# Second layer norm statistics split between Vector and GpSimd, and reordering of the y transposes, exp(k) transposes and Vector stages within a step

A Trainium2 kernel in raw Bass, reviewed for correctness before it was run.

## The reference

~~~python
import numpy as np
import jax
import jax.numpy as jnp
def _softmax(x, axis=-1):
    return jax.nn.softmax(x, axis=axis)
def _gelu(x):
    return jax.nn.gelu(x, approximate=True)
def _silu(x):
    return jax.nn.silu(x)
def _sigmoid(x):
    return jax.nn.sigmoid(x)
def _layernorm(x, axis=-1, eps=1e-05):
    m = jnp.mean(x, axis=axis, keepdims=True)
    v = jnp.var(x, axis=axis, keepdims=True)
    return (x - m) / jnp.sqrt(v + eps)
def _scatter_add(tgt, idx, src, axis=0):
    return tgt.at[idx].add(src)
def _segment_sum(src, seg, n):
    return jax.ops.segment_sum(src, seg, n)
kernel_name = 'mk_cond_seq_d1_seqx_r4_61c717'
def setup_inputs(seed: int=0):
    np.random.seed(seed)
    _w = jnp.asarray
    def _rec_inputs():
        import jax
        import jax.numpy as jnp
        _rk = jax.random.key(seed)
        x = 7.22e-05 + 1 * jax.random.normal(jax.random.fold_in(_rk, 1), (128, 64, 256), jnp.float32)
        _lenS = 64 - jax.random.randint(jax.random.fold_in(_rk, 7), (128,), 0, max(1, 64 // 4) + 1, jnp.int32)
        _lenS2 = 64 - jax.random.randint(jax.random.fold_in(_rk, 8), (128,), 0, max(1, 64 // 4) + 1, jnp.int32)
        cond_2048 = 0.00782532 + 1.00527 * jax.random.normal(jax.random.fold_in(_rk, 11), (128, 512), jnp.float32)
        _validS = jnp.arange(64)[None, :] < _lenS[:, None]
        _validS2 = jnp.arange(64)[None, :] < _lenS2[:, None]
        _causal = jnp.tril(jnp.ones((64, 64), dtype=bool))
        mask_BxSx1_fk1 = jnp.where(jnp.ones((128, 64, 1), dtype=bool), 1.0, 0.0).astype(jnp.float32)
        return (x, cond_2048, mask_BxSx1_fk1)
    x, cond_2048, mask_BxSx1_fk1 = _rec_inputs()
    def _L0_cond_setup():
        import jax, jax.numpy as jnp
        import numpy as np
        B, T, D, H, TE = (4, 512, 256, 8, 512)
        EPS = 1e-05
        def _ln(x, w, b):
            m = jnp.mean(x, axis=-1, keepdims=True)
            v = jnp.mean((x - m) ** 2, axis=-1, keepdims=True)
            return (x - m) * jax.lax.rsqrt(v + EPS) * w + b
        key = jax.random.key(seed)
        ks = jax.random.split(key, 16)
        s = 0.02
        inp = {'x': jax.random.normal(ks[0], (B, T, D), jnp.float32), 'emb': jax.random.normal(ks[1], (B, TE), jnp.float32), 'src_mask': (jax.random.uniform(ks[2], (B, T, 1)) > 0.2).astype(jnp.float32), 'num_head': H, 'ln_w': jnp.ones((D,), jnp.float32), 'ln_b': jnp.zeros((D,), jnp.float32), 'Wq': jax.random.normal(ks[3], (D, D), jnp.float32) * s, 'bq': jnp.zeros((D,), jnp.float32), 'Wk': jax.random.normal(ks[4], (D, D), jnp.float32) * s, 'bk': jnp.zeros((D,), jnp.float32), 'Wv': jax.random.normal(ks[5], (D, D), jnp.float32) * s, 'bv': jnp.zeros((D,), jnp.float32), 'W_emb': jax.random.normal(ks[6], (TE, 2 * D), jnp.float32) * s, 'b_emb': jnp.zeros((2 * D,), jnp.float32), 'ln2_w': jnp.ones((D,), jnp.float32), 'ln2_b': jnp.zeros((D,), jnp.float32), 'W_out': jax.random.normal(ks[7], (D, D), jnp.float32) * s, 'b_out': jnp.zeros((D,), jnp.float32)}
        return inp
    _L0_cond_all = _L0_cond_setup()
    _L0_cond_in = {k: v for k, v in _L0_cond_all.items() if k in ('ln_w', 'ln_b', 'Wq', 'bq', 'Wk', 'bk', 'Wv', 'bv', 'W_emb', 'b_emb', 'ln2_w', 'ln2_b', 'W_out', 'b_out')}
    del _L0_cond_all
    return {'x': x, 'cond_2048': cond_2048, 'mask_BxSx1_fk1': mask_BxSx1_fk1, 'L0_cond_ln_w': _L0_cond_in['ln_w'], 'L0_cond_ln_b': _L0_cond_in['ln_b'], 'L0_cond_Wq': _L0_cond_in['Wq'], 'L0_cond_bq': _L0_cond_in['bq'], 'L0_cond_Wk': _L0_cond_in['Wk'], 'L0_cond_bk': _L0_cond_in['bk'], 'L0_cond_Wv': _L0_cond_in['Wv'], 'L0_cond_bv': _L0_cond_in['bv'], 'L0_cond_W_emb': _L0_cond_in['W_emb'], 'L0_cond_b_emb': _L0_cond_in['b_emb'], 'L0_cond_ln2_w': _L0_cond_in['ln2_w'], 'L0_cond_ln2_b': _L0_cond_in['ln2_b'], 'L0_cond_W_out': _L0_cond_in['W_out'], 'L0_cond_b_out': _L0_cond_in['b_out']}
def reference(x, cond_2048, mask_BxSx1_fk1, L0_cond_ln_w, L0_cond_ln_b, L0_cond_Wq, L0_cond_bq, L0_cond_Wk, L0_cond_bk, L0_cond_Wv, L0_cond_bv, L0_cond_W_emb, L0_cond_b_emb, L0_cond_ln2_w, L0_cond_ln2_b, L0_cond_W_out, L0_cond_b_out):
    import jax
    import jax.numpy as jnp
    def _L0_cond_ref(x, emb, src_mask, num_head, ln_w, ln_b, Wq, bq, Wk, bk, Wv, bv, W_emb, b_emb, ln2_w, ln2_b, W_out, b_out):
        import jax, jax.numpy as jnp
        import numpy as np
        B, T, D, H, TE = (4, 512, 256, 8, 512)
        EPS = 1e-05
        def _ln(x, w, b):
            m = jnp.mean(x, axis=-1, keepdims=True)
            v = jnp.mean((x - m) ** 2, axis=-1, keepdims=True)
            return (x - m) * jax.lax.rsqrt(v + EPS) * w + b
        b, t, d = x.shape
        h = num_head
        dh = d // h
        xn = _ln(x, ln_w, ln_b)
        q = xn @ Wq + bq
        k = xn @ Wk + bk + (1.0 - src_mask) * -1000000.0
        q = jax.nn.softmax(q.reshape(b, t, h, dh), axis=-1)
        k = jax.nn.softmax(k.reshape(b, t, h, dh), axis=1)
        v = ((xn @ Wv + bv) * src_mask).reshape(b, t, h, dh)
        att = jnp.einsum('bnhd,bnhl->bhdl', k, v)
        y = jnp.einsum('bnhd,bhdl->bnhl', q, att).reshape(b, t, d)
        emb_out = (jax.nn.silu(emb) @ W_emb + b_emb)[:, None, :]
        scale, shift = jnp.split(emb_out, 2, axis=2)
        hh = _ln(y, ln2_w, ln2_b) * (1.0 + scale) + shift
        hh = jax.nn.silu(hh) @ W_out + b_out
        return x + hh
    x = _L0_cond_ref(x, cond_2048, mask_BxSx1_fk1, 8, L0_cond_ln_w, L0_cond_ln_b, L0_cond_Wq, L0_cond_bq, L0_cond_Wk, L0_cond_bk, L0_cond_Wv, L0_cond_bv, L0_cond_W_emb, L0_cond_b_emb, L0_cond_ln2_w, L0_cond_ln2_b, L0_cond_W_out, L0_cond_b_out)
    return x
_drawn_inputs = setup_inputs
def setup_inputs(seed=0):
    import zlib
    import numpy as np
    out = dict(_drawn_inputs(seed))
    spreads = {'L0_cond_ln_w': (1.0, 0.6),
     'L0_cond_ln_b': (0.0, 0.1),
     'L0_cond_bq': (0.0, 0.8),
     'L0_cond_bk': (0.0, 0.8),
     'L0_cond_bv': (0.0, 0.1),
     'L0_cond_b_emb': (0.0, 0.1),
     'L0_cond_ln2_w': (1.0, 0.2),
     'L0_cond_ln2_b': (0.0, 0.464),
     'L0_cond_b_out': (0.0, 0.1)}
    factors = {'L0_cond_Wq': 8.0, 'L0_cond_Wk': 8.0}
    for name, (base, spread) in spreads.items():
        noise = np.random.default_rng([zlib.crc32(name.encode()), seed]).standard_normal(out[name].shape)
        drawn = base * np.exp(spread * noise) if base else spread * noise
        out[name] = jnp.asarray(drawn.astype(out[name].dtype))
    for name, factor in factors.items():
        out[name] = (out[name] * factor).astype(out[name].dtype)
    return out
~~~

## The kernel before

This version passed the check below.

~~~python
import numpy as np
import concourse.bass as bass
from concourse import mybir
from contextlib import ExitStack
def build_layer(nc, x, cond_t, mask_cols, mask_rows, ln_w, ln_b, wq, bq, wk, bk, wv, bv, w_emb, b_emb,
                ln2_w, ln2_b, w_out, b_out, out):
    fp32 = mybir.dt.float32
    f32r = mybir.dt.float32r
    ALU = mybir.AluOpType
    ACT = mybir.ActivationFunctionType
    AX = mybir.AxisListType
    P = 128
    ROWS, D = x.shape
    BATCH, SEQ = mask_rows.shape
    HEADS = 8
    DH = D // HEADS
    C = D // P
    HC = HEADS // C
    GT = 512
    G = ROWS // GT
    T = GT // P
    GB = GT // SEQ
    E = cond_t.shape[0]
    EC = E // P
    AW = DH + 1
    EPS = 1e-5
    ctx = ExitStack()
    with ctx:
        def sb(name, shape, dt=fp32):
            return ctx.enter_context(nc.sbuf_tensor(name, shape, dt))
        def sem(name):
            return ctx.enter_context(nc.semaphore(name))
        x_all = sb("x_all", [P, G, T * D])
        w_qv_hi = sb("w_qv_hi", [P, C, 2 * D], f32r)
        w_qv_lo = sb("w_qv_lo", [P, C, 2 * D], f32r)
        w_k_hi = sb("w_k_hi", [P, C, D], f32r)
        w_k_lo = sb("w_k_lo", [P, C, D], f32r)
        w_o_hi = sb("w_o_hi", [P, C, D], f32r)
        w_o_lo = sb("w_o_lo", [P, C, D], f32r)
        bo_all = sb("bo_all", [P, D])
        ident = sb("ident", [P, P])
        mod_scale = sb("mod_scale", [P, C, BATCH])
        mod_shift = sb("mod_shift", [P, C, BATCH])
        mask_c = sb("mask_c", [P, ROWS // P])
        n_row = sb("n_row", [2, ROWS], f32r)
        ones2 = sb("ones2", [2, P], f32r)
        neg_half = sb("neg_half", [P, T])
        emb = sb("emb", [P, 2 * C, BATCH])
        lnw = sb("lnw", [P, C])
        lnb = sb("lnb", [P, C])
        ln2w = sb("ln2w", [P, C])
        ln2b = sb("ln2b", [P, C])
        b_e = sb("b_e", [P, 2 * C])
        brow = sb("brow", [1, 3 * D])
        fold = sb("fold", [P, C, P])
        inv_row = sb("inv_row", [1, P])
        mask_r = sb("mask_r", [P, SEQ])
        n_hi = sb("n_hi", [P, SEQ], f32r)
        n_lo = sb("n_lo", [P, SEQ], f32r)
        xstat = sb("xstat", [P, T, 6])
        xmv = sb("xmv", [P, T, 2])
        xr = sb("xr", [P, 4, T])
        xhat = sb("xhat", [P, 2, T, D])
        xt_hi = sb("xt_hi", [P, C, GT], f32r)
        xt_lo = sb("xt_lo", [P, C, GT], f32r)
        kmax = sb("kmax", [P, C, GB])
        k_t = sb("k_t", [P, 2, C, GT])
        qmax = sb("qmax", [P, T, HEADS])
        q_s = sb("q_s", [P, 2, T, D])
        v_s = sb("v_s", [P, 2, T, HEADS, AW])
        e_k = sb("e_k", [P, T, D])
        kv = sb("kv", [P, GB, C, HC * AW])
        rk = sb("rk", [P, 2, GB // 2, C])
        q_t = sb("q_t", [P, C, GT])
        rq = sb("rq", [P, T, HEADS])
        y_s = sb("y_s", [P, T, D])
        ystat = sb("ystat", [P, T, 6])
        ymv = sb("ymv", [P, T, 2])
        yr = sb("yr", [P, 4, T])
        z_s = sb("z_s", [P, C, GT])
        th = sb("th", [P, C, GT])
        h_s = sb("h_s", [P, C, GT])
        h_hi = sb("h_hi", [P, C, GT], f32r)
        h_lo = sb("h_lo", [P, C, GT], f32r)
        w_qv = q_t
        w_o = y_s[:, 0:C, :]
        w_k = y_s[:, C:2 * C, :]
        w_e = k_t[:, :, :, :].rearrange("p a c n -> p (a c) n")
        cond = th[:, 0, :].rearrange("p (c b) -> p c b", c=EC)
        tanh_c = th[:, 1, :].rearrange("p (c b) -> p c b", c=EC)
        def bank(name):
            return ctx.enter_context(nc.psum_tensor(name, [P, 512], fp32))
        bt = [bank("bt0"), bank("bt1")]
        be = [bank("be0"), bank("be1")]
        bk_ = [bank("bk0"), bank("bk1")]
        bv_ = [bank("bv0"), bank("bv1")]
        bqv = bv_ + bk_
        w_in = sem("w_in")
        m_in = sem("m_in")
        c_in = sem("c_in")
        n_rows_in = sem("n_rows_in")
        x_in = [sem("x_in0"), sem("x_in1")]
        stored = sem("stored")
        pool_init = sem("pool_init")
        id_zero = sem("id_zero")
        fold_ready = sem("fold_ready")
        beta_done = sem("beta_done")
        tanh_c_ready = sem("tanh_c_ready")
        silu_c_ready = sem("silu_c_ready")
        emb_done = sem("emb_done")
        n_ready = sem("n_ready")
        setup_v = sem("setup_v")
        weights_ready = sem("weights_ready")
        mod_ready = sem("mod_ready")
        xstat_d = sem("xstat_d")
        xmv_d = sem("xmv_d")
        xr_d = sem("xr_d")
        xhat_d = sem("xhat_d")
        xt_d = sem("xt_d")
        hi_d = sem("hi_d")
        lo_d = sem("lo_d")
        k_d = sem("k_d")
        kmax_d = sem("kmax_d")
        ksub_d = sem("ksub_d")
        kexp_d = sem("kexp_d")
        qv_d = sem("qv_d")
        v_d = sem("v_d")
        qmax_d = sem("qmax_d")
        qsub_d = sem("qsub_d")
        qexp_d = sem("qexp_d")
        ekt_d = sem("ekt_d")
        ek_d = sem("ek_d")
        att_d = sem("att_d")
        rk_d = sem("rk_d")
        kv_d = sem("kv_d")
        eqt_d = sem("eqt_d")
        qt_d = sem("qt_d")
        y_d = sem("y_d")
        rq_d = sem("rq_d")
        ys_d = sem("ys_d")
        ystat_d = sem("ystat_d")
        ymv_d = sem("ymv_d")
        yr_d = sem("yr_d")
        yhat_d = sem("yhat_d")
        yhat_a_d = sem("yhat_a_d")
        yt_d = sem("yt_d")
        zs_d = sem("zs_d")
        z_d = sem("z_d")
        th_d = sem("th_d")
        h_d = sem("h_d")
        hhi_d = sem("hhi_d")
        hlo_d = sem("hlo_d")
        xb_d = sem("xb_d")
        o_d = sem("o_d")
        res_d = sem("res_d")
        block = ctx.enter_context(nc.Block())
        def wait(eng, s, n):
            if isinstance(n, int) and n <= 0:
                return
            eng.wait_ge(s, n)
        def wait_apart(eng, s, n):
            wait(eng, s, n)
            if not isinstance(n, int):
                eng.nop(nofuse=True)
        def steps(eng, body):
            def at(i):
                body(i, i % 2, i + 1 < G, 0 <= i < G, 0 <= i - 1 < G, 0 <= i - 2 < G)
            for i in (-1, 0, 1, 2):
                at(i)
            with eng.Fori(1, G // 2 - 1) as turn:
                body(2 * turn + 1, 1, True, True, True, True)
                body(2 * turn + 2, 0, True, True, True, True)
            for i in range(G - 1, G + 2):
                at(i)
        x_h = x.rearrange("(g t p) d -> g p t d", t=T, p=P)
        o_h = out.rearrange("(g t p) d -> g p t d", t=T, p=P)
        def group_of(tensor, g):
            return tensor[:, g:g + 1, :] if isinstance(g, int) else tensor[:, bass.ds(g, 1), :]
        def span(g, n):
            return slice(g * n, g * n + n) if isinstance(g, int) else bass.ds(g * n, n)
        @block.sync
        def _(sp):
            def load_x(g, parity):
                sp.dma_start(group_of(x_all, g).rearrange("p g (t d) -> p (g t) d", t=T),
                             x_h[span(g, 1)].rearrange("g p t d -> p (g t) d")).then_inc(x_in[parity], 16)
            load_x(0, 0)
            sp.dma_start(w_qv[:, :, 0:D], wq.rearrange("(c p) n -> p c n", p=P)).then_inc(w_in, 16)
            sp.dma_start(w_qv[:, :, D:2 * D], wv.rearrange("(c p) n -> p c n", p=P)).then_inc(w_in, 16)
            sp.dma_start(w_k, wk.rearrange("(c p) n -> p c n", p=P)).then_inc(w_in, 16)
            load_x(1, 1)
            sp.dma_start(w_o, w_out.rearrange("(c p) n -> p c n", p=P)).then_inc(w_in, 16)
            sp.dma_start(bo_all[:, :], b_out[None, :].broadcast_to([P, D])).then_inc(w_in, 16)
            def store(g):
                wait(sp, res_d, 2 * g + 2)
                sp.dma_start(o_h[span(g, 1)].rearrange("g p t d -> p (g t) d"),
                             group_of(x_all, g).rearrange("p g (t d) -> p (g t) d", t=T)).then_inc(stored, 16)
            def body(i, par, N, F, B, O):
                if N and not (isinstance(i, int) and i < 1):
                    wait(sp, xstat_d, 4 * i)
                    load_x(i + 1, 1 - par)
                if O and not (isinstance(i, int) and i < 3):
                    store(i - 3)
            steps(sp, body)
            store(G - 1)
            sp.wait_ge(stored, 16 * G)
        @block.gpsimd
        def _(pool):
            for dst, src in ((lnw, ln_w), (lnb, ln_b), (ln2w, ln2_w), (ln2b, ln2_b), (b_e, b_emb)):
                pool.dma_start(dst[:, :], src).then_inc(m_in, 16)
            pool.dma_start(brow[:, 0:D], bq[None, :]).then_inc(m_in, 16)
            pool.dma_start(brow[:, D:2 * D], bv[None, :]).then_inc(m_in, 16)
            pool.dma_start(brow[:, 2 * D:3 * D], bk[None, :]).then_inc(m_in, 16)
            pool.dma_start(mask_c[:, :], mask_cols).then_inc(m_in, 16)
            pool.dma_start(mask_r[:, :], mask_rows).then_inc(m_in, 16)
            pool.memset(ident[:, :], 0.0).then_inc(id_zero, 1)
            pool.memset(neg_half[:, :], -0.5).then_inc(pool_init, 1)
            pool.wait_ge(id_zero, 1)
            pool.affine_select(out=ident[:, :], in_=ident[:, :], compare_op=ALU.not_equal, fill=1.0, base=0,
                               pattern=[[-1, P]], channel_multiplier=1).then_inc(pool_init, 1)
            pool.memset(inv_row[:, :], 1.0 / D).then_inc(pool_init, 1)
            pool.memset(ones2[:, :].bitcast(fp32), 1.0).then_inc(pool_init, 1)
            pool.memset(v_s[:, :, :, :, DH:AW], 1.0).then_inc(pool_init, 1)
            pool.memset(kv[:, :, :, :], 0.0).then_inc(pool_init, 1)
            def body(i, par, N, F, B, O):
                if O:
                    g = i - 2
                    if isinstance(g, int) and g == 0:
                        pool.wait_ge(mod_ready, C)
                    for c in range(C):
                        wait(pool, zs_d, 2 * g + c + 1)
                        nc.gpsimd.tensor_tensor(
                            z_s[:, c, :].rearrange("p (b s) -> p b s", s=SEQ),
                            z_s[:, c, :].rearrange("p (b s) -> p b s", s=SEQ),
                            mod_shift[:, c, span(g, GB)].unsqueeze(2).broadcast_to([P, GB, SEQ]),
                            ALU.add).then_inc(z_d, 1)
                if N:
                    g = i + 1
                    if isinstance(g, int) and g == 0:
                        pool.wait_ge(pool_init, 1)
                    wait(pool, xhat_d, 4 * g)
                    wait_apart(pool, xmv_d, 4 * g + 4)
                    nc.gpsimd.tensor_scalar(xr[:, 0, :], xmv[:, :, 1], 1.0, EPS, ALU.mult, ALU.add).then_inc(xr_d, 1)
                    wait(pool, xr_d, 4 * g + 1)
                    nc.gpsimd.tensor_tensor(xr[:, 1, :], xr[:, 0, :], neg_half[:, :], ALU.pow).then_inc(xr_d, 1)
                    wait(pool, xr_d, 4 * g + 2)
                    nc.gpsimd.tensor_tensor(xr[:, 2, :], xmv[:, :, 0], xr[:, 1, :], ALU.mult).then_inc(xr_d, 1)
                    wait_apart(pool, xr_d, 4 * g + 3)
                    nc.gpsimd.tensor_scalar(xr[:, 3, :], xr[:, 2, :], -1.0, 1.0, ALU.mult, ALU.add).then_inc(xr_d, 1)
                if F:
                    g = i
                    if isinstance(g, int) and g == 0:
                        pool.wait_ge(w_in, 80)
                    wait(pool, xhat_d, 4 * g + 4)
                    xg = group_of(x_all, g).rearrange("p g (t d) -> p (g t) d", t=T)
                    nc.gpsimd.tensor_tensor(xg, xg, bo_all[:, :].unsqueeze(1).broadcast_to([P, T, D]),
                                            ALU.add).then_inc(xb_d, 1)
                if O:
                    g = i - 2
                    for c in range(C):
                        wait(pool, hhi_d, 2 * g + c + 1)
                        wait(pool, o_d, 2 * g)
                        nc.gpsimd.tensor_tensor(h_lo[:, c, :], h_s[:, c, :], h_hi[:, c, :].bitcast(fp32),
                                                ALU.subtract).then_inc(hlo_d, 1)
                if B:
                    g = i - 1
                    wait(pool, yhat_d, 2 * g)
                    wait(pool, yhat_a_d, 2 * g)
                    wait_apart(pool, ymv_d, 4 * g + 4)
                    nc.gpsimd.tensor_scalar(yr[:, 0, :], ymv[:, :, 1], 1.0, EPS, ALU.mult, ALU.add).then_inc(yr_d, 1)
                    wait(pool, yr_d, 4 * g + 1)
                    nc.gpsimd.tensor_tensor(yr[:, 1, :], yr[:, 0, :], neg_half[:, :], ALU.pow).then_inc(yr_d, 1)
                    wait(pool, yr_d, 4 * g + 2)
                    nc.gpsimd.tensor_tensor(yr[:, 2, :], ymv[:, :, 0], yr[:, 1, :], ALU.mult).then_inc(yr_d, 1)
                    wait_apart(pool, yr_d, 4 * g + 3)
                    nc.gpsimd.tensor_scalar(yr[:, 3, :], yr[:, 2, :], -1.0, 0.0, ALU.mult, ALU.add).then_inc(yr_d, 1)
                    wait_apart(pool, yr_d, 4 * g + 4)
                    for t in (0, 1):
                        nc.gpsimd.tensor_scalar(y_s[:, t, :], y_s[:, t, :], yr[:, 1, t:t + 1], yr[:, 3, t:t + 1],
                                                ALU.mult, ALU.add).then_inc(yhat_d, 1)
            steps(pool, body)
        @block.scalar
        def _(act):
            act.dma_start(cond[:, :, :], cond_t.rearrange("(c p) b -> p c b", p=P)).then_inc(c_in, 16)
            act.dma_start(w_e[:, :, :], w_emb.rearrange("(c p) n -> p c n", p=P)).then_inc(c_in, 16)
            act.wait_ge(c_in, 32)
            nc.scalar.activation(tanh_c[:, :, :], cond[:, :, :], ACT.Tanh, scale=0.5).then_inc(tanh_c_ready, 1)
            act.wait_ge(n_ready, 2)
            act.dma_start(n_row[0:1, :].bitcast(fp32).rearrange("o (b s) -> o b s", s=SEQ),
                          n_hi[:, :].bitcast(fp32)).then_inc(n_rows_in, 16)
            act.dma_start(n_row[1:2, :].bitcast(fp32).rearrange("o (b s) -> o b s", s=SEQ),
                          n_lo[:, :].bitcast(fp32)).then_inc(n_rows_in, 16)
            def v_tile(i, par, t):
                wait(act, qv_d, 4 * i + t + 1)
                if t == 0:
                    wait(act, att_d, i - 1)
                nc.scalar.activation(v_s[:, par, t, :, 0:DH],
                                     bqv[t][:, D:2 * D].rearrange("p (h d) -> p h d", d=DH), ACT.Copy,
                                     scale=mask_c[:, i * T + t:i * T + t + 1] if isinstance(i, int)
                                     else mask_c[:, bass.ds(i * T + t, 1)]).then_inc(v_d, 1)
            def kv_blocks(g, e):
                wait(act, rk_d, 2 * g + e + 1)
                if e == 0:
                    wait(act, y_d, 4 * g)
                for h in range(HC):
                    rows = slice(h * DH, h * DH + DH)
                    nc.scalar.activation(
                        kv[rows, e:GB:2, :, h * AW:h * AW + AW],
                        be[e][rows, 0:GB // 2 * C * AW].rearrange("p (b c n) -> p b c n", c=C, n=AW),
                        ACT.Copy).then_inc(kv_d, 1)
            def body(i, par, N, F, B, O):
                if F:
                    for c in range(C):
                        wait(act, xt_d, 2 * i + c + 1)
                        wait(act, qv_d, 4 * i)
                        nc.scalar.activation(xt_hi[:, c, :], bt[c][:, :], ACT.Copy).then_inc(hi_d, 1)
                if B:
                    g = i - 1
                    for e in range(2):
                        wait(act, ekt_d, 2 * g + e + 1)
                        wait(act, att_d, g)
                        nc.scalar.activation(e_k[:, 2 * e:2 * e + 2, :].rearrange("p t d -> p (t d)"), be[e][:, :],
                                             ACT.Copy).then_inc(ek_d, 1)
                if O:
                    g = i - 2
                    for c in range(C):
                        wait(act, z_d, 2 * g + c + 1)
                        wait(act, h_d, 2 * g)
                        nc.scalar.activation(th[:, c, :], z_s[:, c, :], ACT.Tanh, scale=0.5).then_inc(th_d, 1)
                if F:
                    for c in range(C):
                        wait(act, ksub_d, 2 * i + c + 1)
                        nc.scalar.activation(k_t[:, par, c, :], k_t[:, par, c, :], ACT.Exp).then_inc(kexp_d, 1)
                if B:
                    kv_blocks(i - 1, 0)
                    kv_blocks(i - 1, 1)
                if F:
                    v_tile(i, par, 0)
                    v_tile(i, par, 1)
                if O:
                    g = i - 2
                    for c in range(C):
                        wait(act, h_d, 2 * g + c + 1)
                        wait(act, o_d, 2 * g)
                        nc.scalar.activation(h_hi[:, c, :], h_s[:, c, :], ACT.Copy).then_inc(hhi_d, 1)
                if N:
                    g = i + 1
                    wait(act, xr_d, 4 * g + 4)
                    wait(act, xt_d, 2 * g - 2)
                    for t in range(T):
                        nc.scalar.activation(xhat[:, 1 - par, t, :],
                                             group_of(x_all, g)[:, :, t * D:t * D + D].rearrange("p g n -> p (g n)"),
                                             ACT.Identity, scale=xr[:, 1, t:t + 1],
                                             bias=xr[:, 3, t:t + 1]).then_inc(xhat_d, 1)
                if F:
                    v_tile(i, par, 2)
                    v_tile(i, par, 3)
                if B:
                    g = i - 1
                    wait(act, yr_d, 4 * g + 4)
                    for t in (2, 3):
                        nc.scalar.activation(y_s[:, t, :], y_s[:, t, :], ACT.Identity, scale=yr[:, 1, t:t + 1],
                                             bias=yr[:, 3, t:t + 1]).then_inc(yhat_a_d, 1)
                if F:
                    for e in range(2):
                        wait(act, qsub_d, 4 * i + 2 * e + 2)
                        q2 = q_s[:, par, 2 * e:2 * e + 2, :].rearrange("p t d -> p (t d)")
                        nc.scalar.activation(q2, q2, ACT.Exp).then_inc(qexp_d, 1)
            act.wait_ge(m_in, 160)
            steps(act, body)
        @block.vector
        def _(dve):
            done = [0]
            def link(ins):
                done[0] += 1
                ins.then_inc(setup_v, 1)
                dve.wait_ge(setup_v, done[0])
            def x_stats(g, parity):
                first = isinstance(g, int)
                wait(dve, x_in[parity], 16 * (g // 2 + 1) if first else 8 * (g - parity) + 16)
                wait(dve, xr_d, 4 * g)
                for t in range(T):
                    nc.vector.bn_stats(xstat[:, t, :], group_of(x_all, g)[:, :, t * D:t * D + D]
                                       .rearrange("p g n -> p (g n)")).then_inc(xstat_d, 1)
                for t in range(T):
                    wait_apart(dve, xstat_d, 4 * g + t + 1)
                    nc.vector.bn_aggr(xmv[:, t, :], xstat[:, t, :]).then_inc(xmv_d, 1)
            def setup():
                dve.wait_ge(m_in, 160)
                dve.wait_ge(pool_init, 6)
                link(nc.vector.tensor_tensor(lnb[:, :], lnb[:, :], lnw[:, :], ALU.subtract))
                link(nc.vector.memset(fold[:, :, :], 1.0))
                for c in range(C):
                    nc.vector.tensor_scalar(fold[:, c, :], fold[:, c, :], lnb[:, c:c + 1], 1.0 / D,
                                            ALU.mult, ALU.mult).then_inc(fold_ready, 1)
                link(nc.vector.tensor_scalar(mask_r[:, :], mask_r[:, :], -1.0, 1.0, ALU.mult, ALU.add))
                link(nc.vector.tensor_scalar(mask_r[:, :], mask_r[:, :], -1000000.0, None, ALU.mult))
                nc.vector.tensor_copy(n_hi[:, :], mask_r[:, :]).then_inc(n_ready, 1)
                dve.wait_ge(n_ready, 1)
                nc.vector.tensor_tensor(n_lo[:, :], mask_r[:, :], n_hi[:, :].bitcast(fp32),
                                        ALU.subtract).then_inc(n_ready, 1)
                dve.wait_ge(w_in, 80)
                dve.wait_ge(beta_done, 1)
                for c in range(C):
                    link(nc.vector.scalar_tensor_tensor(w_qv[:, c, :], w_qv[:, c, :], lnw[:, c:c + 1], bv_[0][:, :],
                                                        ALU.mult, ALU.add))
                    link(nc.vector.scalar_tensor_tensor(w_k[:, c, :], w_k[:, c, :], lnw[:, c:c + 1],
                                                        bk_[0][:, 0:D], ALU.mult, ALU.add))
                link(nc.vector.tensor_scalar(w_o, w_o, 0.5, None, ALU.mult))
                for w, hi, lo in ((w_qv[:, :, :], w_qv_hi, w_qv_lo), (w_k, w_k_hi, w_k_lo), (w_o, w_o_hi, w_o_lo)):
                    link(nc.vector.tensor_copy(hi[:, :, :], w))
                    nc.vector.tensor_tensor(lo[:, :, :], w, hi[:, :, :].bitcast(fp32),
                                            ALU.subtract).then_inc(weights_ready, 1)
                dve.wait_ge(tanh_c_ready, 1)
                nc.vector.scalar_tensor_tensor(tanh_c[:, :, :], tanh_c[:, :, :], 1.0, cond[:, :, :],
                                               ALU.add, ALU.mult).then_inc(silu_c_ready, 1)
                dve.wait_ge(emb_done, 1)
                for j in range(2 * C):
                    last = nc.vector.tensor_scalar(emb[:, j, :], bk_[1][:, j * BATCH:(j + 1) * BATCH], 0.5,
                                                   b_e[:, j:j + 1], ALU.mult, ALU.add)
                link(last)
                link(nc.vector.tensor_scalar(emb[:, 0:C, :], emb[:, 0:C, :], 1.0, None, ALU.add))
                for c in range(C):
                    nc.vector.tensor_scalar(mod_scale[:, c, :], emb[:, c, :], ln2w[:, c:c + 1], None,
                                            ALU.mult)
                    nc.vector.scalar_tensor_tensor(mod_shift[:, c, :], emb[:, c, :], ln2b[:, c:c + 1],
                                                   emb[:, C + c, :], ALU.mult, ALU.add).then_inc(mod_ready, 1)
            def q_tiles(i, par, tiles):
                q = [b[:, 0:D].rearrange("p (h d) -> p h d", d=DH) for b in bqv]
                for t in tiles:
                    wait(dve, v_d, 4 * i + t + 1)
                    wait(dve, qsub_d, 4 * i + t - 3)
                    nc.vector.tensor_reduce(out=qmax[:, t, :], in_=q[t], axis=AX.X, op=ALU.max).then_inc(qmax_d, 1)
                for t in tiles:
                    if t == 0:
                        wait(dve, eqt_d, 2 * i - 2)
                    wait(dve, qmax_d, 4 * i + t + 1)
                    nc.vector.tensor_tensor(q_s[:, par, t, :].rearrange("p (h d) -> p h d", d=DH), q[t],
                                            qmax[:, t, :].unsqueeze(2).broadcast_to([P, HEADS, DH]),
                                            ALU.subtract).then_inc(qsub_d, 1)
            def body(i, par, N, F, B, O):
                if O:
                    g = i - 2
                    for c in range(C):
                        wait(dve, yt_d, 2 * g + c + 1)
                        wait(dve, h_d, 2 * g)
                        nc.vector.tensor_tensor(
                            z_s[:, c, :].rearrange("p (b s) -> p b s", s=SEQ),
                            be[c][:, :].rearrange("p (b s) -> p b s", s=SEQ),
                            mod_scale[:, c, span(g, GB)].unsqueeze(2).broadcast_to([P, GB, SEQ]),
                            ALU.mult).then_inc(zs_d, 1)
                if F:
                    for c in range(C):
                        wait(dve, hi_d, 2 * i + c + 1)
                        nc.vector.tensor_tensor(xt_lo[:, c, :], bt[c][:, :], xt_hi[:, c, :].bitcast(fp32),
                                                ALU.subtract).then_inc(lo_d, 1)
                if N:
                    x_stats(i + 1, 1 - par)
                if F:
                    for c in range(C):
                        wait(dve, k_d, 2 * i + c + 1)
                        wait(dve, ksub_d, 2 * i + c - 1)
                        kk = bk_[c][:, :].rearrange("p (b s) -> p b s", s=SEQ)
                        nc.vector.tensor_reduce(out=kmax[:, c, :], in_=kk, axis=AX.X, op=ALU.max).then_inc(kmax_d, 1)
                        wait(dve, kmax_d, 2 * i + c + 1)
                        if c == 0:
                            wait(dve, ekt_d, 2 * i - 2)
                        nc.vector.tensor_tensor(k_t[:, par, c, :].rearrange("p (b s) -> p b s", s=SEQ), kk,
                                                kmax[:, c, :].unsqueeze(2).broadcast_to([P, GB, SEQ]),
                                                ALU.subtract).then_inc(ksub_d, 1)
                if O:
                    g = i - 2
                    for c in range(C):
                        wait(dve, th_d, 2 * g + c + 1)
                        wait(dve, hlo_d, 2 * g)
                        nc.vector.scalar_tensor_tensor(h_s[:, c, :], th[:, c, :], 1.0, z_s[:, c, :],
                                                       ALU.add, ALU.mult).then_inc(h_d, 1)
                if B:
                    g = i - 1
                    wait(dve, att_d, g + 1)
                    wait(dve, qt_d, 2 * g)
                    for e in range(2):
                        sums = be[e][:, 0:GB // 2 * C * AW].rearrange("p (b c n) -> p b c n", c=C, n=AW)
                        nc.vector.reciprocal(rk[:, e, :, :], sums[:, :, :, DH]).then_inc(rk_d, 1)
                if B:
                    g = i - 1
                    wait(dve, rk_d, 2 * g + 2)
                    wait(dve, y_d, 4 * g)
                    for c in range(C):
                        wait(dve, eqt_d, 2 * g + c + 1)
                        nc.vector.tensor_tensor(
                            q_t[:, c, :].rearrange("p (b e s) -> p b e s", e=2, s=SEQ),
                            bt[c][:, :].rearrange("p (b e s) -> p b e s", e=2, s=SEQ),
                            rk[:, :, :, c].rearrange("p e b -> p b e").unsqueeze(3)
                            .broadcast_to([P, GB // 2, 2, SEQ]), ALU.mult).then_inc(qt_d, 1)
                if F:
                    q_tiles(i, par, (0, 1))
                if B:
                    g = i - 1
                    y_of = [b[:, 0:C * HC * AW].rearrange("p (h n) -> p h n", n=AW) for b in be + bt]
                    def y_norm(t):
                        wait(dve, rq_d, 4 * g + t + 1)
                        nc.vector.tensor_tensor(y_s[:, t, :].rearrange("p (h d) -> p h d", d=DH),
                                                y_of[t][:, :, 0:DH],
                                                rq[:, t, :].unsqueeze(2).broadcast_to([P, HEADS, DH]),
                                                ALU.mult).then_inc(ys_d, 1)
                    def y_stat(t):
                        wait(dve, ys_d, 4 * g + t + 1)
                        nc.vector.bn_stats(ystat[:, t, :], y_s[:, t, :]).then_inc(ystat_d, 1)
                    wait(dve, yt_d, 2 * g)
                    wait(dve, ys_d, 4 * g)
                    wait(dve, yr_d, 4 * g)
                    for t in range(T):
                        wait(dve, y_d, 4 * g + t + 1)
                        nc.vector.reciprocal(rq[:, t, :], y_of[t][:, :, DH]).then_inc(rq_d, 1)
                        if t > 1:
                            y_stat(t - 2)
                        if t > 0:
                            y_norm(t - 1)
                    y_stat(T - 2)
                    y_norm(T - 1)
                    y_stat(T - 1)
                    for t in range(T):
                        wait_apart(dve, ystat_d, 4 * g + t + 1)
                        nc.vector.bn_aggr(ymv[:, t, :], ystat[:, t, :]).then_inc(ymv_d, 1)
                if F:
                    q_tiles(i, par, (2, 3))
                if O:
                    g = i - 2
                    wait(dve, xb_d, g + 1)
                    for e in range(2):
                        wait(dve, o_d, 2 * g + e + 1)
                        xg = group_of(x_all, g)[:, :, 2 * e * D:2 * e * D + 2 * D].rearrange("p g n -> p (g n)")
                        nc.vector.tensor_tensor(xg, bv_[e][:, :], xg, ALU.add).then_inc(res_d, 1)
            setup()
            steps(dve, body)
        @block.tensor
        def _(pe):
            def mm(dst, lhsT, rhs, start, stop):
                return nc.tensor.matmul(dst, lhsT, rhs, start=start, stop=stop)
            pe.wait_ge(w_in, 80)
            pe.wait_ge(fold_ready, C)
            for dst, w, b0, n in ((bv_[0], w_qv, 0, 2 * D), (bk_[0], w_k, 2 * D, D)):
                for c in range(C):
                    mm(dst[:, 0:n], fold[:, c, :], w[:, c, :], c == 0, False)
                last = mm(dst[:, 0:n], inv_row[:, :], brow[:, b0:b0 + n], False, True)
            last.then_inc(beta_done, 1)
            pe.wait_ge(silu_c_ready, 1)
            pe.wait_ge(c_in, 32)
            for j in range(2 * C):
                for c in range(EC):
                    last = mm(bk_[1][:, j * BATCH:(j + 1) * BATCH], w_e[:, c, j * P:(j + 1) * P], tanh_c[:, c, :],
                              c == 0, c == EC - 1)
            last.then_inc(emb_done, 1)
            def qv_tile(i, t):
                if t < 2:
                    wait(pe, qsub_d, 4 * i + t - 3)
                    wait(pe, res_d, 2 * (i - 3) + t + 1)
                else:
                    wait(pe, ksub_d, 2 * i + t - 1)
                tok = slice(t * P, t * P + P)
                parts = [(xt_hi, w_qv_hi), (xt_hi, w_qv_lo), (xt_lo, w_qv_hi)]
                for n, (a, w) in enumerate(parts):
                    for c in range(C):
                        last = mm(bqv[t][:, :], a[:, c, tok], w[:, c, :], n + c == 0,
                                  n == len(parts) - 1 and c == C - 1)
                last.then_inc(qv_d, 1)
            def body(i, par, N, F, B, O):
                if F:
                    for c in range(C):
                        if c == 0:
                            wait(pe, xhat_d, 4 * i + 4)
                        wait(pe, ys_d, 4 * (i - 2) + c + 3)
                        for t in range(T):
                            last = nc.tensor.transpose(bt[c][:, t * P:t * P + P], xhat[:, par, t, c * P:c * P + P],
                                                       ident[:, :])
                        last.then_inc(xt_d, 1)
                if B:
                    g = i - 1
                    wait(pe, kexp_d, 2 * g + 2)
                    for e in range(2):
                        wait(pe, zs_d, 2 * (g - 1) + e + 1)
                        for t in (2 * e, 2 * e + 1):
                            for c in range(C):
                                last = nc.tensor.transpose(be[e][:, (t % 2) * D + c * P:(t % 2) * D + c * P + P],
                                                           k_t[:, 1 - par, c, t * P:t * P + P], ident[:, :])
                        last.then_inc(ekt_d, 1)
                if F:
                    for c in range(C):
                        out_c = slice(c * P, c * P + P)
                        wait_apart(pe, qsub_d, 4 * i + c - 1)
                        mm(bk_[c][:, :], ones2[:, :], n_row[:, span(i, GT)], True, False)
                        wait(pe, hi_d, 2 * i + 2)
                        for j in range(C):
                            mm(bk_[c][:, :], w_k_hi[:, j, out_c], xt_hi[:, j, :], False, False)
                            mm(bk_[c][:, :], w_k_lo[:, j, out_c], xt_hi[:, j, :], False, False)
                        wait(pe, lo_d, 2 * i + 2)
                        for j in range(C):
                            last = mm(bk_[c][:, :], w_k_hi[:, j, out_c], xt_lo[:, j, :], False, j == C - 1)
                        last.then_inc(k_d, 1)
                if B:
                    g = i - 1
                    wait(pe, qexp_d, 2 * g + 2)
                    for c in range(C):
                        wait(pe, lo_d, 2 * (g + 1) + c + 1 if F else 2 * G)
                        for t in range(T):
                            last = nc.tensor.transpose(bt[c][:, t * P:t * P + P], q_s[:, 1 - par, t, c * P:c * P + P],
                                                       ident[:, :])
                        last.then_inc(eqt_d, 1)
                if B:
                    g = i - 1
                    wait(pe, ek_d, 2 * g + 2)
                    wait_apart(pe, v_d, 4 * g + 4)
                    for b in range(GB):
                        t, e = b // 2, b % 2
                        rows = slice(e * SEQ, e * SEQ + SEQ)
                        for c in range(C):
                            col = (t * C + c) * AW
                            for h in range(HC):
                                ch = c * P + h * DH
                                last = mm(be[e][h * DH:h * DH + DH, col:col + AW], e_k[rows, t, ch:ch + DH],
                                          v_s[rows, 1 - par, t, c * HC + h, :], True, True)
                    last.then_inc(att_d, 1)
                if F:
                    qv_tile(i, 0)
                    qv_tile(i, 1)
                if B:
                    g = i - 1
                    wait(pe, kv_d, 8 * g + 8)
                    wait(pe, qt_d, 2 * g + 2)
                    for t in range(T):
                        yb = be[t] if t < 2 else bt[t - 2]
                        for c in range(C):
                            for e in range(2):
                                last = mm(yb[e * SEQ:e * SEQ + SEQ, c * HC * AW:(c + 1) * HC * AW],
                                          q_t[:, c, t * P + e * SEQ:t * P + e * SEQ + SEQ], kv[:, 2 * t + e, c, :],
                                          True, True)
                        last.then_inc(y_d, 1)
                if F:
                    qv_tile(i, 2)
                    qv_tile(i, 3)
                if O:
                    g = i - 2
                    wait(pe, hlo_d, 2 * g + 2)
                    parts = [(h_hi, w_o_hi), (h_hi, w_o_lo), (h_lo, w_o_hi)]
                    for e in range(2):
                        wait(pe, qsub_d, 4 * i + e + 1 if F else 4 * G)
                        if not F:
                            wait(pe, res_d, 2 * g + e - 1)
                        for t in (2 * e, 2 * e + 1):
                            for n, (a, w) in enumerate(parts):
                                for c in range(C):
                                    last = mm(bv_[e][:, (t % 2) * D:(t % 2) * D + D], a[:, c, t * P:t * P + P],
                                              w[:, c, :], n + c == 0, n == len(parts) - 1 and c == C - 1)
                        last.then_inc(o_d, 1)
                if B:
                    g = i - 1
                    wait(pe, yhat_d, 2 * g + 2)
                    wait(pe, yhat_a_d, 2 * g + 2)
                    for c in range(C):
                        wait(pe, ys_d, 4 * g + c + 1)
                        for t in range(T):
                            last = nc.tensor.transpose(be[c][:, t * P:t * P + P], y_s[:, t, c * P:c * P + P],
                                                       ident[:, :])
                        last.then_inc(yt_d, 1)
            pe.wait_ge(pool_init, 6)
            pe.wait_ge(n_rows_in, 32)
            pe.wait_ge(weights_ready, 3)
            steps(pe, body)
_ARGS = ["x", "cond_t", "mask_cols", "mask_rows", "ln_w", "ln_b", "wq", "bq", "wk", "bk", "wv", "bv", "w_emb",
         "b_emb", "ln2_w", "ln2_b", "w_out", "b_out"]
def kernel(x, cond_2048, mask_BxSx1_fk1, L0_cond_ln_w, L0_cond_ln_b, L0_cond_Wq, L0_cond_bq, L0_cond_Wk, L0_cond_bk,
           L0_cond_Wv, L0_cond_bv, L0_cond_W_emb, L0_cond_b_emb, L0_cond_ln2_w, L0_cond_ln2_b, L0_cond_W_out,
           L0_cond_b_out):
    import concourse.bacc as _bacc
    from concourse.bass_utils import run_bass_kernel_spmd as _run
    b, s, d = x.shape
    P = 128
    def columns(v):
        return np.ascontiguousarray(np.asarray(v).reshape(-1, P).T)
    mask = np.asarray(mask_BxSx1_fk1)
    arrays = [np.asarray(x).reshape(b * s, d), np.ascontiguousarray(np.asarray(cond_2048).T), columns(mask.reshape(-1)),
              mask.reshape(b, s), columns(L0_cond_ln_w), columns(L0_cond_ln_b), L0_cond_Wq, L0_cond_bq, L0_cond_Wk,
              L0_cond_bk, L0_cond_Wv, L0_cond_bv, L0_cond_W_emb, columns(L0_cond_b_emb), columns(L0_cond_ln2_w),
              columns(L0_cond_ln2_b), L0_cond_W_out, L0_cond_b_out]
    nc = _bacc.Bacc("TRN2", target_bir_lowering=False, num_devices=1)
    feed, args = {}, []
    for name, a in zip(_ARGS, arrays):
        a = np.ascontiguousarray(a)
        feed[f"in_{name}"] = a
        args.append(nc.dram_tensor(f"in_{name}", a.shape, mybir.dt.from_np(a.dtype), kind="ExternalInput").ap())
    out = nc.dram_tensor("out_0", (b * s, d), mybir.dt.float32, kind="ExternalOutput").ap()
    build_layer(nc, *args, out)
    r = _run(nc, [feed], core_ids=[0])
    return r.results[0]["out_0"].reshape(b, s, d)
~~~

## The change

The change shortens the GpSimd chain for the second layer norm. Vector now produces var+eps and the negated mean, so GpSimd only does the power, one multiply and its two tiles. The y transposes move from the end of one step to just after the x transposes of the next. The exp(k) transposes go between the two halves of the k projection, and Vector runs the xt residual first and the silu product later, so that TensorE waits less.

~~~diff
--- before.py
+++ after.py
@@ -139,8 +139,9 @@
         rq_d = sem("rq_d")
         ys_d = sem("ys_d")
         ystat_d = sem("ystat_d")
         ymv_d = sem("ymv_d")
+        yve_d = sem("yve_d")
         yr_d = sem("yr_d")
         yhat_d = sem("yhat_d")
         yhat_a_d = sem("yhat_a_d")
         yt_d = sem("yt_d")
@@ -264,17 +265,13 @@
                 if B:
                     g = i - 1
                     wait(pool, yhat_d, 2 * g)
                     wait(pool, yhat_a_d, 2 * g)
-                    wait_apart(pool, ymv_d, 4 * g + 4)
-                    nc.gpsimd.tensor_scalar(yr[:, 0, :], ymv[:, :, 1], 1.0, EPS, ALU.mult, ALU.add).then_inc(yr_d, 1)
-                    wait(pool, yr_d, 4 * g + 1)
+                    wait(pool, yve_d, 2 * g + 2)
                     nc.gpsimd.tensor_tensor(yr[:, 1, :], yr[:, 0, :], neg_half[:, :], ALU.pow).then_inc(yr_d, 1)
-                    wait(pool, yr_d, 4 * g + 2)
-                    nc.gpsimd.tensor_tensor(yr[:, 2, :], ymv[:, :, 0], yr[:, 1, :], ALU.mult).then_inc(yr_d, 1)
-                    wait_apart(pool, yr_d, 4 * g + 3)
-                    nc.gpsimd.tensor_scalar(yr[:, 3, :], yr[:, 2, :], -1.0, 0.0, ALU.mult, ALU.add).then_inc(yr_d, 1)
-                    wait_apart(pool, yr_d, 4 * g + 4)
+                    wait(pool, yr_d, 2 * g + 1)
+                    nc.gpsimd.tensor_tensor(yr[:, 3, :], yr[:, 2, :], yr[:, 1, :], ALU.mult).then_inc(yr_d, 1)
+                    wait_apart(pool, yr_d, 2 * g + 2)
                     for t in (0, 1):
                         nc.gpsimd.tensor_scalar(y_s[:, t, :], y_s[:, t, :], yr[:, 1, t:t + 1], yr[:, 3, t:t + 1],
                                                 ALU.mult, ALU.add).then_inc(yhat_d, 1)
             steps(pool, body)
@@ -355,9 +352,9 @@
                     v_tile(i, par, 2)
                     v_tile(i, par, 3)
                 if B:
                     g = i - 1
-                    wait(act, yr_d, 4 * g + 4)
+                    wait(act, yr_d, 2 * g + 2)
                     for t in (2, 3):
                         nc.scalar.activation(y_s[:, t, :], y_s[:, t, :], ACT.Identity, scale=yr[:, 1, t:t + 1],
                                              bias=yr[:, 3, t:t + 1]).then_inc(yhat_a_d, 1)
                 if F:
@@ -437,8 +434,13 @@
                     nc.vector.tensor_tensor(q_s[:, par, t, :].rearrange("p (h d) -> p h d", d=DH), q[t],
                                             qmax[:, t, :].unsqueeze(2).broadcast_to([P, HEADS, DH]),
                                             ALU.subtract).then_inc(qsub_d, 1)
             def body(i, par, N, F, B, O):
+                if F:
+                    for c in range(C):
+                        wait(dve, hi_d, 2 * i + c + 1)
+                        nc.vector.tensor_tensor(xt_lo[:, c, :], bt[c][:, :], xt_hi[:, c, :].bitcast(fp32),
+                                                ALU.subtract).then_inc(lo_d, 1)
                 if O:
                     g = i - 2
                     for c in range(C):
                         wait(dve, yt_d, 2 * g + c + 1)
@@ -447,13 +449,8 @@
                             z_s[:, c, :].rearrange("p (b s) -> p b s", s=SEQ),
                             be[c][:, :].rearrange("p (b s) -> p b s", s=SEQ),
                             mod_scale[:, c, span(g, GB)].unsqueeze(2).broadcast_to([P, GB, SEQ]),
                             ALU.mult).then_inc(zs_d, 1)
-                if F:
-                    for c in range(C):
-                        wait(dve, hi_d, 2 * i + c + 1)
-                        nc.vector.tensor_tensor(xt_lo[:, c, :], bt[c][:, :], xt_hi[:, c, :].bitcast(fp32),
-                                                ALU.subtract).then_inc(lo_d, 1)
                 if N:
                     x_stats(i + 1, 1 - par)
                 if F:
                     for c in range(C):
@@ -466,15 +463,8 @@
                             wait(dve, ekt_d, 2 * i - 2)
                         nc.vector.tensor_tensor(k_t[:, par, c, :].rearrange("p (b s) -> p b s", s=SEQ), kk,
                                                 kmax[:, c, :].unsqueeze(2).broadcast_to([P, GB, SEQ]),
                                                 ALU.subtract).then_inc(ksub_d, 1)
-                if O:
-                    g = i - 2
-                    for c in range(C):
-                        wait(dve, th_d, 2 * g + c + 1)
-                        wait(dve, hlo_d, 2 * g)
-                        nc.vector.scalar_tensor_tensor(h_s[:, c, :], th[:, c, :], 1.0, z_s[:, c, :],
-                                                       ALU.add, ALU.mult).then_inc(h_d, 1)
                 if B:
                     g = i - 1
                     wait(dve, att_d, g + 1)
                     wait(dve, qt_d, 2 * g)
@@ -491,8 +481,15 @@
                             q_t[:, c, :].rearrange("p (b e s) -> p b e s", e=2, s=SEQ),
                             bt[c][:, :].rearrange("p (b e s) -> p b e s", e=2, s=SEQ),
                             rk[:, :, :, c].rearrange("p e b -> p b e").unsqueeze(3)
                             .broadcast_to([P, GB // 2, 2, SEQ]), ALU.mult).then_inc(qt_d, 1)
+                if O:
+                    g = i - 2
+                    for c in range(C):
+                        wait(dve, th_d, 2 * g + c + 1)
+                        wait(dve, hlo_d, 2 * g)
+                        nc.vector.scalar_tensor_tensor(h_s[:, c, :], th[:, c, :], 1.0, z_s[:, c, :],
+                                                       ALU.add, ALU.mult).then_inc(h_d, 1)
                 if F:
                     q_tiles(i, par, (0, 1))
                 if B:
                     g = i - 1
@@ -507,9 +504,9 @@
                         wait(dve, ys_d, 4 * g + t + 1)
                         nc.vector.bn_stats(ystat[:, t, :], y_s[:, t, :]).then_inc(ystat_d, 1)
                     wait(dve, yt_d, 2 * g)
                     wait(dve, ys_d, 4 * g)
-                    wait(dve, yr_d, 4 * g)
+                    wait(dve, yr_d, 2 * g)
                     for t in range(T):
                         wait(dve, y_d, 4 * g + t + 1)
                         nc.vector.reciprocal(rq[:, t, :], y_of[t][:, :, DH]).then_inc(rq_d, 1)
                         if t > 1:
@@ -521,8 +518,12 @@
                     y_stat(T - 1)
                     for t in range(T):
                         wait_apart(dve, ystat_d, 4 * g + t + 1)
                         nc.vector.bn_aggr(ymv[:, t, :], ystat[:, t, :]).then_inc(ymv_d, 1)
+                    wait(dve, yhat_a_d, 2 * g)
+                    wait_apart(dve, ymv_d, 4 * g + 4)
+                    nc.vector.tensor_scalar(yr[:, 0, :], ymv[:, :, 1], 1.0, EPS, ALU.mult, ALU.add).then_inc(yve_d, 1)
+                    nc.vector.tensor_scalar(yr[:, 2, :], ymv[:, :, 0], -1.0, None, ALU.mult).then_inc(yve_d, 1)
                 if F:
                     q_tiles(i, par, (2, 3))
                 if O:
                     g = i - 2
@@ -563,8 +564,17 @@
                     for c in range(C):
                         last = mm(bqv[t][:, :], a[:, c, tok], w[:, c, :], n + c == 0,
                                   n == len(parts) - 1 and c == C - 1)
                 last.then_inc(qv_d, 1)
+            def exp_k_transposed(g, par):
+                wait(pe, kexp_d, 2 * g + 2)
+                for e in range(2):
+                    wait(pe, zs_d, 2 * (g - 1) + e + 1)
+                    for t in (2 * e, 2 * e + 1):
+                        for c in range(C):
+                            last = nc.tensor.transpose(be[e][:, (t % 2) * D + c * P:(t % 2) * D + c * P + P],
+                                                       k_t[:, 1 - par, c, t * P:t * P + P], ident[:, :])
+                    last.then_inc(ekt_d, 1)
             def body(i, par, N, F, B, O):
                 if F:
                     for c in range(C):
                         if c == 0:
@@ -573,20 +583,20 @@
                         for t in range(T):
                             last = nc.tensor.transpose(bt[c][:, t * P:t * P + P], xhat[:, par, t, c * P:c * P + P],
                                                        ident[:, :])
                         last.then_inc(xt_d, 1)
-                if B:
-                    g = i - 1
-                    wait(pe, kexp_d, 2 * g + 2)
-                    for e in range(2):
-                        wait(pe, zs_d, 2 * (g - 1) + e + 1)
-                        for t in (2 * e, 2 * e + 1):
-                            for c in range(C):
-                                last = nc.tensor.transpose(be[e][:, (t % 2) * D + c * P:(t % 2) * D + c * P + P],
-                                                           k_t[:, 1 - par, c, t * P:t * P + P], ident[:, :])
-                        last.then_inc(ekt_d, 1)
-                if F:
-                    for c in range(C):
+                if O:
+                    g = i - 2
+                    wait(pe, yhat_d, 2 * g + 2)
+                    wait(pe, yhat_a_d, 2 * g + 2)
+                    for c in range(C):
+                        wait(pe, ys_d, 4 * g + c + 1)
+                        for t in range(T):
+                            last = nc.tensor.transpose(be[c][:, t * P:t * P + P], y_s[:, t, c * P:c * P + P],
+                                                       ident[:, :])
+                        last.then_inc(yt_d, 1)
+                for c in range(C):
+                    if F:
                         out_c = slice(c * P, c * P + P)
                         wait_apart(pe, qsub_d, 4 * i + c - 1)
                         mm(bk_[c][:, :], ones2[:, :], n_row[:, span(i, GT)], True, False)
                         wait(pe, hi_d, 2 * i + 2)
@@ -596,8 +606,10 @@
                         wait(pe, lo_d, 2 * i + 2)
                         for j in range(C):
                             last = mm(bk_[c][:, :], w_k_hi[:, j, out_c], xt_lo[:, j, :], False, j == C - 1)
                         last.then_inc(k_d, 1)
+                    if B and c == 0:
+                        exp_k_transposed(i - 1, par)
                 if B:
                     g = i - 1
                     wait(pe, qexp_d, 2 * g + 2)
                     for c in range(C):
@@ -651,18 +663,8 @@
                                 for c in range(C):
                                     last = mm(bv_[e][:, (t % 2) * D:(t % 2) * D + D], a[:, c, t * P:t * P + P],
                                               w[:, c, :], n + c == 0, n == len(parts) - 1 and c == C - 1)
                         last.then_inc(o_d, 1)
-                if B:
-                    g = i - 1
-                    wait(pe, yhat_d, 2 * g + 2)
-                    wait(pe, yhat_a_d, 2 * g + 2)
-                    for c in range(C):
-                        wait(pe, ys_d, 4 * g + c + 1)
-                        for t in range(T):
-                            last = nc.tensor.transpose(be[c][:, t * P:t * P + P], y_s[:, t, c * P:c * P + P],
-                                                       ident[:, :])
-                        last.then_inc(yt_d, 1)
             pe.wait_ge(pool_init, 6)
             pe.wait_ge(n_rows_in, 32)
             pe.wait_ge(weights_ready, 3)
             steps(pe, body)
~~~

## The check

The check is the build for the chip, then a run in the instruction-level simulator with its race detector on. The run must end, and the outputs must be finite and agree with the reference within bounds. The ways it can end:

A. it passes
B. a data race: two accesses to the same memory (SBUF, PSUM or DRAM) that nothing orders, a PSUM bank conflict among them
C. a semaphore race: a wait that different increments can meet, or an increment or clear that is not ordered with a wait and can change what the wait sees
D. deadlock or hang: instructions wait on each other for ever, whether the build finds the cycle, the simulator stops, or the run times out
E. NaN or inf turns up in an output or on the way
F. wrong values: finite, but they differ from the reference by more than the check allows
G. a read of memory that was never written or still holds another tile's data, or an access out of bounds
H. the build refuses the kernel: no space, an operand or instruction that the hardware rules do not allow, or a check of the builder such as low-precision accumulation
I. the chip stops the program with an error

## The review, before the run

Sizes: G = 16, T = 4, C = 2. Steps run from -1 to 17, and the `Fori` covers 3 to 14.

**bt banks, the place to trust least.** The x transposes used to follow `yt(i-2)`, whose `yhat_d` wait covered every Vector read of y. They now run before it, so `wait(pe, ys_d, 4 * (i - 2) + c + 3)` stands alone.
- bt[c] holds y tile 2+c of group i-2, and `y_norm(2+c)` brings `ys_d` to 4(i-2)+c+3. The guard is exact for both c.
- At i = 1 the values are -1 and 0. No y has been in bt by then, and the earlier reads are covered by step 0's `lo_d` wait.
- At i = 16 there is no x transpose, and `eqt` waits only for `lo_d` 32. It still follows `yt(14)`, which waits for `yhat_d` 30, so group 14's bt reads are over. The `qexp_d` wait covers them as well.

**be banks.** The order is y(i-2), yt(i-2), zs(i-2), ekt(i-1).
- yt waits for `ys_d` 4g+c+1, which is `y_norm(c)`, the last reader of be[c].
- zs waits for `yt_d` 2g+c+1.
- ekt waits for `zs_d` 2(i-2)+e+1. At i = 16 that is 29 and 30, produced by zs(14) in the same step.
- At i = 17 only O holds, and yt(15) still runs.
- ekt is called when `B and c == 0`, so it also runs at i = 16 without F.

**y_s.** yt waits for both yhat semaphores at 2g+2. The next `y_norm` waits for `yt_d` 2(i-1), which includes yt(i-2) from earlier in the same TensorE step.

**yr and ymv.** `yve_d` gets two increments per group and GpSimd waits for 2g+2. `yr_d` now gets two per group. All its waits were rescaled: GpSimd 2g+1 and 2g+2, ScalarE 2g+2, Vector 2g.
- Rows 0 and 2 are rewritten only after `yr_d` 2g, when the previous power and multiply are done.
- Rows 1 and 3 are rewritten after `yhat_d` and `yhat_a_d` 2g.
- ymv is read by Vector after `ymv_d` 4g+4. Its reuse, and that of ystat, is ordered through yve_d, GpSimd and yr_d.
- Each of these semaphores is incremented by one engine only.

**Deadlock, step i.**
- TensorE xt needs only step i-1 results. ScalarE hi follows, then Vector xt_lo.
- yt needs yhat from step i-1, then zs can run. k(c=0) needs `lo_d`, which Vector now produces before it waits for yt. ekt needs zs and the previous step's `kexp_d`; k(c=1) follows.
- Vector h now comes after qt. ScalarE issues th, kexp, both kv blocks and v tiles 0 and 1 before it waits for `h_d`, so rk and qt never depend on a ScalarE instruction stuck behind h.
- Vector's new `yhat_a_d` 2g wait is met by the previous step.
- GpSimd reaches the y chain after hlo, which needs h, and h precedes the y work on Vector. No cycle appears.

**k_t and bk.** ksub(i) writes parity par while ekt(i-1) reads 1-par, and ksub waits for `ekt_d` 2i-2. The k(c=0) accumulation group is closed before ekt starts, and ekt writes different banks.

**z_s, th, h_s.** The h move keeps its `th_d` and `hlo_d` waits. zs still waits for `h_d` 2g.

**Builder.** The file uses `wait_apart` before `tensor_scalar`, `bn_aggr` and certain matmuls when the count is a register. The new Vector `tensor_scalar` uses it, and the GpSimd `tensor_tensor` waits use plain `wait` as before. The `-1.0, None, ALU.mult` form already appears in setup. No new buffer is allocated.

**Numerics.** Row 1 is (var+eps)^-0.5 and row 3 is (-mean)·rstd, the same algebra as before. Every row is written before it is read.

Chances: A 90%, B 4%, C 1%, D 2%, E 0.5%, F 1%, G 0.5%, H 1%, I 0%.

Forecast: A

## The result

The version passed the check.

## Which parts matter

Each of these was run through the same check:

- the change without its part at lines 577 to 664 (from `if B:`) of the kernel before: passed the check

## Why

The check passed, so no race, hang or wrong value was found over the 19 steps from -1 to 17. What follows is why the riskiest places hold. None of the slips named was run.

**bt banks before the x transposes.** In the version before, TensorE ran the y transposes at the end of a step. The x transposes of the next step therefore came after the `yhat_d` and `yhat_a_d` waits. Now they run first, guarded by `wait(pe, ys_d, 4 * (i - 2) + c + 3)`. bt[c] holds y tile 2+c of group i-2, and `y_norm(2 + c)` is its last reader. It brings `ys_d` to exactly 4(i-2)+c+3. A guard one lower would let the transpose overwrite bt[0] while `y_norm(2)` may still read it. In the old order the `yhat_d` and `yhat_a_d` waits ahead of it would have hidden that slip.

**be banks.** Within a step the first users are now, in this order, yt(i-2), zs(i-2), ekt(i-1). zs waits for `yt_d` 2g+c+1, and ekt waits for `zs_d` 2(g-1)+e+1. At i = 16 ekt takes g = 15 and waits for 29 and 30, which zs(14) supplies in that same step. The call sits under `if B and c == 0`, so it also runs there, where F is false. Nested under F, it would have skipped group 15.

**Halved counts on `yr_d`.** GpSimd now increments it twice per group, and every wait was rescaled. Suppose Vector had kept `wait(dve, yr_d, 4 * g)`. At i = 2, g = 1, it would wait for 4 with 2 present. Vector's wait stands before its `yve_d` increments for group 1. GpSimd's y chain, which would supply the rest, waits for `yve_d` 4. The kernel would hang.

**yr and ymv.** Rows 0 and 2 are rewritten by Vector only after `yr_d` 2g, when the previous power and multiply are done. Rows 1 and 3 are rewritten by GpSimd after `yhat_d` and `yhat_a_d` 2g. Vector now both writes and reads ymv, so it needs `wait_apart(dve, ymv_d, 4 * g + 4)`. The Trainium skill's page "VectorE: DVE Perf Modes" says that program order on that engine does not make a read after a write safe.

**Stage order on Vector.** The silu product moved behind the `q_t` product but stays ahead of both `q_tiles` calls. On ScalarE, `v_tile(i, par, 2)` stands behind `h_hi`, which waits for `h_d`. Had the product moved behind `q_tiles(i, par, (2, 3))`, Vector at i = 2 would wait there for `v_d` 11. ScalarE would wait at `h_hi` for an `h_d` that comes later on Vector. The kernel would hang.

**k_t halves.** `exp_k_transposed(i - 1, par)` reads `k_t[:, 1 - par]`, as before, while the `ksub` of group i writes parity par.

**Numbers.** (-mean)·rstd equals -(mean·rstd), since a sign change does not alter the rounding.

The run without the part at lines 577 to 664 also passed. The statistics split and the Vector reordering therefore hold with the old TensorE order too. The new TensorE order with the old Vector order was not run. Nothing shown says whether the change saves time.

## On a chip

The Trainium skill's page "VectorE: DVE Perf Modes" warns that high-rate semaphore increments from one engine can deadlock another on trn2, and asks kernels with dense completion increments from several engines to space them. This kernel increments a semaphore on almost every Vector, ScalarE and GpSimd instruction, and nothing shown says that the simulator models that fault. No chip run or timing is shown either.

## The review in hindsight

The forecast was right. Two steps decided it. One was seeing that after the move "`wait(pe, ys_d, 4 * (i - 2) + c + 3)` stands alone" and then checking the number against the last reader of bt[c], for both halves and at i = 1 and i = 16. The other was tracing the moved silu product against ScalarE's order, where nothing that `rk` and `q_t` need stands behind the `h_d` wait.

The rescaled `yr_d` counts were checked wait by wait, which rules out the most ordinary slip in such a change.

Two gaps are small. The review did not say why an x transpose is safe against the earlier `q_t` read of bt. TensorE's own y stage in the step before waits for `qt_d` 2g+2, so it is. The review also took the new Vector wait `yhat_a_d` 2g only as satisfiable. It adds no ordering, because `wait(dve, yt_d, 2 * g)` just above already follows that count through TensorE.

## What to carry to other kernels

When a stage moves within an engine's program, list the waits it used to place ahead of later stages. Then check that each later stage's own guard covers the true last reader or writer of the memory it overwrites, with the exact count. When the number of increments per group changes, recount every wait on that semaphore on every engine. When a producer and its reader end up on the same Vector engine, keep a semaphore wait between them, since the skill's page says program order does not protect that read.
